# Attention stage of the raw Bass layer: order of the PE tiled matmuls, score buffering, and GpSimd step waits

A Trainium2 kernel in raw Bass, reviewed for correctness before it was run.

## The reference

~~~python
import numpy as np
import jax
import jax.numpy as jnp
def _softmax(x, axis=-1):
    return jax.nn.softmax(x, axis=axis)
def _gelu(x):
    return jax.nn.gelu(x, approximate=True)
def _silu(x):
    return jax.nn.silu(x)
def _sigmoid(x):
    return jax.nn.sigmoid(x)
def _layernorm(x, axis=-1, eps=1e-05):
    m = jnp.mean(x, axis=axis, keepdims=True)
    v = jnp.var(x, axis=axis, keepdims=True)
    return (x - m) / jnp.sqrt(v + eps)
def _scatter_add(tgt, idx, src, axis=0):
    return tgt.at[idx].add(src)
def _segment_sum(src, seg, n):
    return jax.ops.segment_sum(src, seg, n)
kernel_name = 'mk_prb_d1_jaxref_r4_b132f3'
def setup_inputs(seed: int=0):
    np.random.seed(seed)
    _w = jnp.asarray
    def _L0_attn_setup():
        import jax, jax.numpy as jnp
        import numpy as np
        B, S, HID = (4, 1024, 256)
        H, D = (16, 64)
        EPS = 1e-06
        def _phi(x):
            return jax.nn.elu(x) + 1.0
        key = jax.random.key(seed)
        ks = jax.random.split(key, 9)
        sc = 1.0 / np.sqrt(HID)
        return {'x': jax.random.normal(ks[0], (B, S, HID), jnp.float32), 'Wq': jax.random.normal(ks[1], (HID, H * D), jnp.float32) * sc, 'bq': jnp.zeros((H * D,), jnp.float32), 'Wk': jax.random.normal(ks[2], (HID, H * D), jnp.float32) * sc, 'bk': jnp.zeros((H * D,), jnp.float32), 'Wv': jax.random.normal(ks[3], (HID, H * D), jnp.float32) * sc, 'bv': jnp.zeros((H * D,), jnp.float32), 'Wo': jax.random.normal(ks[4], (H * D, HID), jnp.float32) * sc, 'bo': jnp.zeros((HID,), jnp.float32)}
    _L0_attn_in = _L0_attn_setup()
    def _L0_ffn_setup():
        import jax, jax.numpy as jnp
        import numpy as np
        D_MODEL = 256
        DEPTH = 8
        M = 2 ** DEPTH
        N_INTERNAL = M - 1
        B, T = (8, 1024)
        def _leaf_probs(gate):
            BT = gate.shape[0]
            lp = jnp.ones((BT, M), dtype=gate.dtype)
            for level in range(DEPTH):
                n = 2 ** level
                half = M // (2 * n)
                g = gate[:, n - 1:2 * n - 1]
                f = jnp.stack([1.0 - g, g], axis=-1)
                f = jnp.broadcast_to(f[..., None], (BT, n, 2, half))
                lp = lp * f.reshape(BT, M)
            return lp
        key = jax.random.key(seed)
        ks = jax.random.split(key, 7)
        x = jax.random.normal(ks[0], (B, T, D_MODEL), dtype=jnp.float32)
        Wq = jax.random.normal(ks[1], (D_MODEL, D_MODEL), dtype=jnp.float32) * 0.02
        routers = jax.random.normal(ks[2], (N_INTERNAL, D_MODEL), dtype=jnp.float32) * 0.02
        leaf_keys = jax.random.normal(ks[3], (M, D_MODEL), dtype=jnp.float32) * 0.02
        leaf_values = jax.random.normal(ks[4], (M, D_MODEL), dtype=jnp.float32) * 0.02
        Wout_w = jax.random.normal(ks[5], (D_MODEL, D_MODEL), dtype=jnp.float32) * 0.02
        Wout_b = jax.random.normal(ks[6], (D_MODEL,), dtype=jnp.float32) * 0.02
        return {'x': x, 'Wq': Wq, 'routers': routers, 'leaf_keys': leaf_keys, 'leaf_values': leaf_values, 'Wout_w': Wout_w, 'Wout_b': Wout_b}
    _L0_ffn_in = _L0_ffn_setup()
    _d = {'L0_attn_x': _L0_attn_in['x'], 'L0_attn_Wq': _L0_attn_in['Wq'], 'L0_attn_bq': _L0_attn_in['bq'], 'L0_attn_Wk': _L0_attn_in['Wk'], 'L0_attn_bk': _L0_attn_in['bk'], 'L0_attn_Wv': _L0_attn_in['Wv'], 'L0_attn_bv': _L0_attn_in['bv'], 'L0_attn_Wo': _L0_attn_in['Wo'], 'L0_attn_bo': _L0_attn_in['bo'], 'L0_ffn_Wq': _L0_ffn_in['Wq'], 'L0_ffn_routers': _L0_ffn_in['routers'], 'L0_ffn_leaf_keys': _L0_ffn_in['leaf_keys'], 'L0_ffn_leaf_values': _L0_ffn_in['leaf_values'], 'L0_ffn_Wout_w': _L0_ffn_in['Wout_w'], 'L0_ffn_Wout_b': _L0_ffn_in['Wout_b']}
    _x0 = _d['L0_attn_x']
    _d['L0_attn_x'] = jax.random.normal(jax.random.fold_in(jax.random.key(seed), 1), (4, 2048, 256), dtype=_x0.dtype)
    del _x0
    return _d
def reference(L0_attn_x, L0_attn_Wq, L0_attn_bq, L0_attn_Wk, L0_attn_bk, L0_attn_Wv, L0_attn_bv, L0_attn_Wo, L0_attn_bo, L0_ffn_Wq, L0_ffn_routers, L0_ffn_leaf_keys, L0_ffn_leaf_values, L0_ffn_Wout_w, L0_ffn_Wout_b):
    def _L0_attn_ref(x, Wq, bq, Wk, bk, Wv, bv, Wo, bo):
        import jax, jax.numpy as jnp
        import numpy as np
        B, S, HID = (4, 1024, 256)
        H, D = (16, 64)
        EPS = 1e-06
        def _phi(x):
            return jax.nn.elu(x) + 1.0
        bs, n, _ = x.shape
        Q = _phi((x @ Wq + bq).reshape(bs, n, H, D)).transpose(1, 0, 2, 3)
        K = _phi((x @ Wk + bk).reshape(bs, n, H, D)).transpose(1, 0, 2, 3)
        V = (x @ Wv + bv).reshape(bs, n, H, D).transpose(1, 0, 2, 3)
        KV0 = jnp.zeros((bs, H, D, D), x.dtype)
        Ks0 = jnp.zeros((bs, H, D), x.dtype)
        def step(carry, qkv):
            KV, Ks = carry
            qi, ki, vi = qkv
            KV = KV + jnp.einsum('bhd,bhe->bhde', ki, vi)
            Ks = Ks + ki
            num = jnp.einsum('bhd,bhde->bhe', qi, KV)
            den = jnp.einsum('bhd,bhd->bh', qi, Ks)
            return ((KV, Ks), num / (den[..., None] + EPS))
        _, out = jax.lax.scan(step, (KV0, Ks0), (Q, K, V))
        out = out.transpose(1, 0, 2, 3).reshape(bs, n, H * D)
        return out @ Wo + bo
    def _L0_ffn_ref(x, Wq, routers, leaf_keys, leaf_values, Wout_w, Wout_b):
        import jax, jax.numpy as jnp
        import numpy as np
        D_MODEL = 256
        DEPTH = 8
        M = 2 ** DEPTH
        N_INTERNAL = M - 1
        B, T = (8, 1024)
        def _leaf_probs(gate):
            BT = gate.shape[0]
            lp = jnp.ones((BT, M), dtype=gate.dtype)
            for level in range(DEPTH):
                n = 2 ** level
                half = M // (2 * n)
                g = gate[:, n - 1:2 * n - 1]
                f = jnp.stack([1.0 - g, g], axis=-1)
                f = jnp.broadcast_to(f[..., None], (BT, n, 2, half))
                lp = lp * f.reshape(BT, M)
            return lp
        Bv, Tv, d = x.shape
        q = jnp.einsum('btd,ed->bte', x, Wq)
        q_flat = q.reshape(Bv * Tv, d)
        gate = jax.nn.sigmoid(q_flat @ routers.T)
        leaf_prob = _leaf_probs(gate)
        ret = (leaf_prob @ leaf_values).reshape(Bv, Tv, d)
        return jnp.einsum('btd,ed->bte', ret, Wout_w) + Wout_b
    x = L0_attn_x
    xn = _layernorm(x, axis=-1)
    x = x + _L0_attn_ref(xn, L0_attn_Wq, L0_attn_bq, L0_attn_Wk, L0_attn_bk, L0_attn_Wv, L0_attn_bv, L0_attn_Wo, L0_attn_bo) + _L0_ffn_ref(xn, L0_ffn_Wq, L0_ffn_routers, L0_ffn_leaf_keys, L0_ffn_leaf_values, L0_ffn_Wout_w, L0_ffn_Wout_b)
    return x
_drawn_inputs = setup_inputs
def setup_inputs(seed=0):
    import zlib
    import numpy as np
    out = dict(_drawn_inputs(seed))
    spreads = {'L0_attn_bq': (0.0, 0.8),
     'L0_attn_bk': (0.0, 0.8),
     'L0_attn_bv': (0.0, 0.1),
     'L0_attn_bo': (0.0, 0.1)}
    factors = {'L0_attn_Wq': 6.16,
     'L0_attn_Wk': 3.405,
     'L0_ffn_Wq': 8.0,
     'L0_ffn_routers': 8.0,
     'L0_ffn_leaf_values': 8.0,
     'L0_ffn_Wout_w': 8.0,
     'L0_ffn_Wout_b': 2.793}
    for name, (base, spread) in spreads.items():
        noise = np.random.default_rng([zlib.crc32(name.encode()), seed]).standard_normal(out[name].shape)
        drawn = base * np.exp(spread * noise) if base else spread * noise
        out[name] = jnp.asarray(drawn.astype(out[name].dtype))
    for name, factor in factors.items():
        out[name] = (out[name] * factor).astype(out[name].dtype)
    return out
~~~

## The kernel before

This version failed with a data race:

~~~text
PsumBankConflict: PSUM bank conflict (core 0): PE WRITE(o_pair) and the earlier PE WRITE(o_pair) both use PSUM bank 5, partitions 0-31, and nothing orders them: the earlier instruction is PE instruction #154 and engine PE is only synchronized with PE instructions through #131. PSUM collision: two Tensor Engine matmuls from different row tiles (stationary operands at SBUF partitions 64 and 0, tiling mode 64x64) write the same PSUM bank quadrant (partitions 0-63 and 0-63) without ordering. The PE array runs different row tiles of one tiling mode concurrently; on trn2 this is NRT error 1004 (PSUM_COLLISION) at 4 or more fp32 columns per matmul and silently wrong sums at 1-2 columns. Order the two with a semaphore wait, or put them on different banks. (neuron-cc's scheduler fences such pairs, in a pass concourse does not run; Tile serializes the accesses to each PSUM bank.)
Prior Instruction I-7892 :  PE Matmult out=[dt.float32@o_pair_set+707:[[1024, 64], [1, 65]]] in=[dt.float32@snaps_set+29445:[[455, 64], [1, 65]], dt.float32@qT_set+65920:[[1024, 64], [1, 64]]] start_tensor_calc=False stop_tensor_calc=False tile_size=(64, 64) tile_position=(64, 0) 
Current Instruction I-7897 :  PE Matmult out=[dt.float32@o_pair_set+512:[[1024, 64], [1, 65]]] in=[dt.float32@v_aug_set+65:[[4160, 64], [1, 65]], dt.float32@aT_set+256:[[512, 64], [1, 64]]] start_tensor_calc=False stop_tensor_calc=True tile_size=(64, 64) tile_position=(0, 0) 
~~~

~~~python
from contextlib import ExitStack
import concourse.bass as bass
from concourse import mybir
ALU = mybir.AluOpType
ACT = mybir.ActivationFunctionType
F32 = mybir.dt.float32
F32R = mybir.dt.float32r
P = 128
HEADS, D = 16, 64
PAIRS = HEADS // 2
TOK = 512
CH = TOK // P
CHUNKS = TOK // D
AUG = D + 1
HALF = PAIRS // 2
EPS_ATTN = 1e-6
EPS_NORM = 1e-5
W0, W1, S0, S1, O0, O1 = range(6)
def unit_fills(g, p, blocks):
    n = g * PAIRS + p
    ahead = divmod(n + 2, PAIRS) if n + 2 < blocks * PAIRS else None
    more = g + 1 < blocks
    fills = []
    if ahead:
        fills.append((("K", ahead[1], ahead[0]), W0))
    fills.append((("oT", p, g), O0))
    if ahead:
        fills.append((("Q", ahead[1], ahead[0]), W1))
    if p == 0:
        fills += [(("V1", 0, g), S0), (("V1", 1, g), S1)]
    if p == 1:
        fills += [(("V1", 2, g), S0)]
    if p == 2:
        fills += [(("V1", 3, g), S0)]
        if more:
            fills += [(("xT", 0, g + 1), S1), (("xT", 1, g + 1), O1)]
    if p in (3, 4):
        fills += [(("leaf", p - 3, g), S0)]
        if more:
            fills += [(("V0", p - 3, g + 1), S1)]
    if p in (5, 6) and more:
        fills += [(("V0", p - 3, g + 1), S0), (("gate", p - 5, g + 1), S1)]
    if p == 7:
        fills += [(("y", 0, g), S0), (("y", 1, g), S1)]
    if ahead:
        fills.append((("kT", ahead[1], ahead[0]), W0))
    return fills
FIRST = [(("xT", 0, 0), W0), (("xT", 1, 0), W1), (("V0", 0, 0), O1), (("V0", 1, 0), W0), (("tree", 0, 0), W1),
         (("V0", 2, 0), O1), (("K", 0, 0), W0), (("V0", 3, 0), O1), (("Q", 0, 0), W1), (("tree", 1, 0), O0),
         (("gate", 0, 0), S0), (("gate", 1, 0), S1), (("kT", 0, 0), W0), (("K", 1, 0), W0), (("Q", 1, 0), W1),
         (("kT", 1, 0), W0)]
def attention_and_tree_layer(nc, x, Wq, bq, Wk, bk, Wv, bv, Wo, bo,
                             tree_Wq, routers, leaf_keys, leaf_values, Wout_w, Wout_b, out):
    batches, seq, hid = x.shape
    KT_ = hid // P
    PER_BATCH = seq // TOK
    BLOCKS = batches * PER_BATCH
    UNITS = BLOCKS * PAIRS
    inner = HEADS * D
    leaves = leaf_values.shape[0]
    nodes = routers.shape[0]
    depth = leaves.bit_length() - 1
    LT = leaves // P
    LEVEL_STEPS = 2 * depth + 1
    assert KT_ == 2 and LT == 2 and nodes == leaves - 1 and Wq.shape[1] == inner
    x_rows = x.rearrange("b (t c p) d -> (b t) p c d", c=CH, p=P)
    out_rows = out.rearrange("b (t c p) d -> (b t) p c d", c=CH, p=P)
    bank_of, count_of, uses = {}, {}, [0] * 6
    uses_before = {}
    def enter(fills):
        for name, bank in fills:
            uses[bank] += 1
            bank_of[name], count_of[name] = bank, uses[bank]
    enter(FIRST)
    for n in range(UNITS):
        uses_before[n] = list(uses)
        enter(unit_fills(n // PAIRS, n % PAIRS, BLOCKS))
    def is_first(n):
        return (n // PAIRS) % PER_BATCH == 0
    def is_last(n):
        return (n // PAIRS) % PER_BATCH == PER_BATCH - 1
    sums_after, total = {}, 0
    for n in range(UNITS):
        total += CHUNKS - (1 if is_last(n) else 0)
        sums_after[n] = total
    sums_after[-1] = 0
    with ExitStack() as ctx:
        def sb(name, shape, dt=F32):
            return ctx.enter_context(nc.sbuf_tensor(name, shape, dt))
        def sem(name):
            return ctx.enter_context(nc.semaphore(name))
        wq = sb("wq", [P, 2, KT_, inner], F32R)
        wk = sb("wk", [P, 2, KT_, inner], F32R)
        wv = sb("wv", [P, 2, KT_, inner], F32R)
        wo = sb("wo", [P, 2, PAIRS, hid], F32R)
        route = sb("route", [P, 2, KT_, leaves], F32R)
        tree_w = sb("tree_w", [P, 2, LT, hid], F32R)
        ident = sb("ident", [P, P])
        bias_rows = sb("bias_rows", [2 * PAIRS, P])
        neg_bias = sb("neg_bias", [P, 2 * PAIRS])
        bias_one = sb("bias_one", [P, 2 * PAIRS])
        bv_all = sb("bv_all", [P, inner])
        y_bias = sb("y_bias", [P, 2, hid])
        minus_half = sb("minus_half", [P, CH])
        x_in = sb("x_in", [P, 2, CH, hid])
        y_buf = sb("y_buf", [P, CH, hid])
        xn = sb("xn", [P, CH, hid])
        stats = sb("stats", [P, CH, 6])
        mean_var = sb("mean_var", [P, CH, 2])
        rstd = sb("rstd", [P, CH])
        xnT = sb("xnT", [P, 2, 2, KT_, TOK], F32R)
        v_aug = sb("v_aug", [P, 2, CH, 2 * HALF * AUG])
        ffn_tok = sb("ffn_tok", [P, CH * leaves * 2 + CH * leaves // 2])
        gate = ffn_tok[:, 0:CH * leaves].rearrange("p (c n) -> p c n", c=CH)
        leaf_even = ffn_tok[:, CH * leaves:2 * CH * leaves].rearrange("p (c n) -> p c n", c=CH)
        leaf_odd = ffn_tok[:, 2 * CH * leaves:].rearrange("p (c n) -> p c n", c=CH)
        leafT = sb("leafT", [P, 2, LT, TOK], F32R)
        kT = sb("kT", [P, 2, TOK])
        qT = sb("qT", [P, 2, TOK])
        ex = sb("ex", [P, 2, TOK])
        k_tok = sb("k_tok", [P, CH, P])
        aT = sb("aT", [P, 2, CH, D])
        snaps = sb("snaps", [P, CHUNKS - 1, AUG])
        state = sb("state", [P, 2, PAIRS, AUG])
        o_tok = sb("o_tok", [P, CH, P])
        den = sb("den", [P, 2, CH])
        rden = sb("rden", [P, 2, CH])
        with nc.sbuf_tensor("stage", [P, 4, KT_ * inner], F32) as stage:
            pass
        oT = sb("oT", [P, 2, PAIRS, TOK], F32R)
        def weight_halves(weights, staged, tiles, source):
            staged = staged.rearrange("p (t n) -> p t n", t=tiles)
            source = source.rearrange("(t p) n -> p t n", p=P)
            if tiles == KT_:
                at = [(slice(None), slice(None), slice(i * inner // 2, (i + 1) * inner // 2)) for i in range(2)]
            else:
                at = [(slice(None), slice(i * tiles // 2, (i + 1) * tiles // 2), slice(None)) for i in range(2)]
            return [(source[a], staged[a], weights[:, 0][a], weights[:, 1][a]) for a in at]
        halves = {}
        for j, (name, weights, tiles, source) in enumerate((("wv", wv, KT_, Wv), ("wk", wk, KT_, Wk),
                                                            ("wq", wq, KT_, Wq), ("wo", wo, PAIRS, Wo))):
            for i, parts in enumerate(weight_halves(weights, stage[:, j], tiles, source)):
                halves[f"{name}{i}"] = parts
        HI_ORDER = ["wv0", "wv1", "wk0", "wk1", "wq0", "wq1", "wo0", "wo1"]
        LO_VECTOR = ["wv0", "wk0", "wq0", "wo0", "wo1"]
        LO_POOL = ["wv1", "wk1", "wq1"]
        small = [ffn_tok[:, i * 2 * hid:(i + 1) * 2 * hid].rearrange("p (t n) -> p t n", t=2) for i in range(4)]
        routers_in, tree_wq_in, leaf_in, wout_in = small
        tree_cols = [xn[:, 0:2].rearrange("p c n -> p (c n)"), xn[:, 2:4].rearrange("p c n -> p (c n)"),
                     k_tok[:, :, :].rearrange("p c n -> p (c n)")]
        leafvT, woutT, routersT = [t.rearrange("p (t n) -> p t n", t=2) for t in tree_cols]
        def banks(name):
            return ctx.enter_context(nc.psum_tensor(name, [P, 2, 512], F32))
        w_pair, s_pair, o_pair, kv_pair = banks("w_pair"), banks("s_pair"), banks("o_pair"), banks("kv_pair")
        bank_at = [pair[:, i] for pair in (w_pair, s_pair, o_pair) for i in range(2)]
        def psum_of(name):
            return bank_at[bank_of[name]]
        loaded = {n: sem(f"{n}_loaded") for n in ("wv0", "wv1", "wk0", "wk1", "wq0", "wq1", "wo0", "wo1",
                                                  "small", "bias", "bv", "y_bias")}
        x_loaded = [sem("x0_loaded"), sem("x1_loaded")]
        x_consumed = sem("x_consumed")
        ident_ready = sem("ident_ready")
        consts_ready = sem("consts_ready")
        ones_ready = sem("ones_ready")
        split_hi = sem("split_hi")
        split_lo = sem("split_lo")
        split_lo_pool = sem("split_lo_pool")
        biasT_filled = sem("biasT_filled")
        bias_ready = sem("bias_ready")
        treeT_filled = sem("treeT_filled")
        treeT_ready = sem("treeT_ready")
        route_filled = sem("route_filled")
        route_hi = sem("route_hi")
        route_ready = sem("route_ready")
        pool_step = sem("pool_step")
        stats_step = sem("stats_step")
        moments_ready = sem("moments_ready")
        rstd_ready = sem("rstd_ready")
        xn_ready = sem("xn_ready")
        filled = [sem(f"bank{i}_filled") for i in range(6)]
        drained = [sem(f"bank{i}_drained") for i in range(6)]
        hi_ready = sem("hi_ready")
        relu_ready = sem("relu_ready")
        exp_ready = sem("exp_ready")
        s_filled = sem("s_filled")
        s_copied = sem("s_copied")
        a_masked = sem("a_masked")
        kv_filled = sem("kv_filled")
        sum_ready = sem("sum_ready")
        o_filled = sem("o_filled")
        den_step = sem("den_step")
        o_normed = sem("o_normed")
        oT_hi = sem("oT_hi")
        leaf_step = sem("leaf_step")
        y_stored = sem("y_stored")
        def passes(lhs, rhs):
            return ((lhs(0), rhs(0)), (lhs(0), rhs(1)), (lhs(1), rhs(0)))
        def split_low(eng, name, done):
            _, staged, hi, lo = halves[name]
            eng.wait_ge(split_hi, HI_ORDER.index(name) + 1)
            eng.tensor_tensor(lo, staged, hi.bitcast(F32), ALU.subtract).then_inc(done, 1)
        hi_count, his = {}, 0
        for name in [("xT", 0, 0), ("xT", 1, 0), ("tree", 0, 0), ("tree", 1, 0)] + \
                [f for n in range(UNITS) for f, _ in unit_fills(n // PAIRS, n % PAIRS, BLOCKS) if f[0] in ("xT", "leaf")]:
            his += 1
            hi_count[name] = his
        exp_order = [f for f, _ in FIRST if f[0] in "KQ"] + \
            [f for n in range(UNITS) for f, _ in unit_fills(n // PAIRS, n % PAIRS, BLOCKS) if f[0] in "KQ"]
        exp_count = {f: i + 1 for i, f in enumerate(exp_order)}
        block = ctx.enter_context(nc.Block())
        @block.sync
        def _(sp):
            sp.dma_start(x_in[:, 0], x_rows[0]).then_inc(x_loaded[0], 16)
            for i, b in enumerate((bq, bk)):
                sp.dma_start(bias_rows[i * PAIRS:(i + 1) * PAIRS, :],
                             b.rearrange("(r n) -> r n", n=P)).then_inc(loaded["bias"], 16)
            sp.wait_ge(consts_ready, 1)
            sp.dma_start(routers_in[:, 0], routers[0:P, :]).then_inc(loaded["small"], 16)
            sp.dma_start(routers_in[0:nodes - P, 1], routers[P:nodes, :]).then_inc(loaded["small"], 16)
            for dst, src in ((tree_wq_in, tree_Wq), (leaf_in, leaf_values), (wout_in, Wout_w)):
                sp.dma_start(dst, src.rearrange("(t p) n -> p t n", p=P)).then_inc(loaded["small"], 16)
            def load(name):
                source, staged, _, _ = halves[name]
                sp.dma_start(staged, source).then_inc(loaded[name], 16)
            load("wv0")
            load("wv1")
            sp.dma_start(bv_all[:, :], bv.partition_broadcast(P)).then_inc(loaded["bv"], 16)
            for name in ("wk0", "wk1", "wq0", "wq1"):
                load(name)
            sp.dma_start(x_in[:, 1], x_rows[1]).then_inc(x_loaded[1], 16)
            sp.dma_start(y_bias[:, 0], bo.partition_broadcast(P)).then_inc(loaded["y_bias"], 16)
            sp.dma_start(y_bias[:, 1], Wout_b.partition_broadcast(P)).then_inc(loaded["y_bias"], 16)
            load("wo0")
            load("wo1")
            for g in range(BLOCKS):
                if g + 2 < BLOCKS:
                    sp.wait_ge(x_consumed, g + 1)
                    sp.dma_start(x_in[:, g % 2], x_rows[g + 2]).then_inc(x_loaded[g % 2], 16)
                for i in range(2):
                    name = ("y", i, g)
                    sp.wait_ge(drained[bank_of[name]], count_of[name])
                    sp.dma_start(out_rows[g, :, 2 * i:2 * i + 2, :],
                                 y_buf[:, 2 * i:2 * i + 2, :]).then_inc(y_stored, 16)
            sp.wait_ge(y_stored, 32 * BLOCKS)
        @block.gpsimd
        def _(pool):
            pool.memset(routers_in[:, 1], 0.0).then_inc(consts_ready, 1)
            pool.memset(ident[:, :], 0.0).then_inc(pool_step, 1)
            pool.wait_ge(pool_step, 1)
            pool.affine_select(out=ident[:, :], in_=ident[:, :], compare_op=ALU.not_equal, fill=1.0, base=0,
                               pattern=[[-1, P]], channel_multiplier=1).then_inc(ident_ready, 1)
            pool.memset(minus_half[:, :], -0.5).then_inc(pool_step, 1)
            def ones(half):
                heads = v_aug[:, half].rearrange("p c (h e) -> p c h e", e=AUG)
                pool.memset(heads[:, :, :, D:AUG].rearrange("p c h e -> p c (h e)"), 1.0)\
                    .then_inc(ones_ready, 1)
            def inverse_deviation(g):
                pool.wait_ge(moments_ready, g + 1)
                pool.tensor_scalar(rstd[:, :], mean_var[:, :, 1], EPS_NORM, None, ALU.add).then_inc(rstd_ready, 1)
                pool.wait_ge(rstd_ready, 2 * g + 1)
                pool.tensor_tensor(rstd[:, :], rstd[:, :], minus_half[:, :], ALU.pow).then_inc(rstd_ready, 1)
            pool.wait_ge(pool_step, 2)
            inverse_deviation(0)
            ones(0)
            ones(1)
            for name in LO_POOL:
                split_low(pool, name, split_lo_pool)
            pool.wait_ge(loaded["y_bias"], 32)
            pool.tensor_tensor(y_bias[:, 0], y_bias[:, 0], y_bias[:, 1], ALU.add).then_inc(pool_step, 1)
            pool.wait_ge(pool_step, 3)
            def mask(n):
                pool.wait_ge(s_copied, n + 1)
                for a in range(2):
                    part = aT[a * D:(a + 1) * D].rearrange("p h c q -> p (h c) q")
                    pool.affine_select(out=part, in_=part, compare_op=ALU.is_ge, fill=0.0, base=0,
                                       pattern=[[0, 2 * CH], [1, D]], channel_multiplier=-1).then_inc(a_masked, 1)
                pool.wait_ge(a_masked, 2 * n + 2)
            def residual(g):
                if g:
                    pool.wait_ge(y_stored, 32 * g)
                pool.wait_ge(x_loaded[g % 2], 16 * (g // 2 + 1))
                pool.tensor_tensor(y_buf[:, :, :], x_in[:, g % 2],
                                   y_bias[:, 0].unsqueeze(1).to_broadcast([P, CH, hid]), ALU.add)\
                    .then_inc(x_consumed, 1)
            def gates(g):
                for i in range(2):
                    name = ("gate", i, g)
                    pool.wait_ge(drained[bank_of[name]], count_of[name])
                pool.tensor_scalar(gate, gate, 0.5, 0.5, ALU.mult, ALU.add).then_inc(leaf_step, 1)
            def level(l, g):
                n = 1 << l
                bufs = (leaf_even, leaf_odd)
                src, dst = bufs[l % 2], bufs[(l + 1) % 2]
                kids = dst[:, :, 0:2 * n].rearrange("p c (n k) -> p c n k", k=2)
                left, right = kids[:, :, :, 0], kids[:, :, :, 1]
                g_l = gate[:, :, n - 1:2 * n - 1]
                pool.wait_ge(leaf_step, g * LEVEL_STEPS + 2 * l + 1)
                if l == 0:
                    pool.tensor_copy(right, g_l).then_inc(leaf_step, 1)
                    pool.tensor_scalar(left, g_l, -1.0, 1.0, ALU.mult, ALU.add).then_inc(leaf_step, 1)
                    return
                pool.tensor_tensor(right, src[:, :, 0:n], g_l, ALU.mult).then_inc(leaf_step, 1)
                pool.wait_ge(leaf_step, g * LEVEL_STEPS + 2 * l + 2)
                pool.tensor_tensor(left, src[:, :, 0:n], right, ALU.subtract).then_inc(leaf_step, 1)
            FIRST_LEVELS = {0: range(0, 5), 1: range(5, 7), 2: range(7, depth)}
            mask(0)
            gates(0)
            for n in range(UNITS):
                g, p = divmod(n, PAIRS)
                if n + 1 < UNITS:
                    mask(n + 1)
                if p == 0:
                    if g + 1 < BLOCKS:
                        inverse_deviation(g + 1)
                    residual(g)
                if n in FIRST_LEVELS:
                    for l in FIRST_LEVELS[n]:
                        level(l, 0)
                if p == PAIRS - 1 and g + 1 < BLOCKS:
                    gates(g + 1)
                    for l in range(depth):
                        level(l, g + 1)
        @block.scalar
        def _(act):
            def split_high(name):
                _, staged, hi, _ = halves[name]
                act.wait_ge(loaded[name], 16)
                act.activation(hi, staged, ACT.Copy).then_inc(split_hi, 1)
            def high(name, dst, n_cols=TOK):
                act.wait_ge(filled[bank_of[name]], count_of[name])
                act.activation(dst, psum_of(name)[:, 0:n_cols], ACT.Copy).then_inc(hi_ready, 1)
            def exponential(name):
                kind, p, _ = name
                slot = 0 if kind == "K" else 1
                col = p + (PAIRS if kind == "K" else 0)
                act.wait_ge(filled[bank_of[name]], count_of[name])
                act.activation(ex[:, slot], psum_of(name), ACT.Relu, scale=-1.0, bias=neg_bias[:, col:col + 1])\
                   .then_inc(relu_ready, 1)
                act.wait_ge(relu_ready, exp_count[name])
                act.activation(ex[:, slot], ex[:, slot], ACT.Exp, scale=-1.0).then_inc(exp_ready, 1)
            def half_gates(name):
                i = name[1]
                act.wait_ge(filled[bank_of[name]], count_of[name])
                act.activation(gate[:, 2 * i:2 * i + 2, :].rearrange("p c n -> p (c n)"), psum_of(name),
                               ACT.Tanh, scale=0.5).then_inc(drained[bank_of[name]], 1)
            def copy_keys(name):
                act.wait_ge(filled[bank_of[name]], count_of[name])
                act.activation(k_tok[:, :, :].rearrange("p c n -> p (c n)"), psum_of(name), ACT.Copy)\
                   .then_inc(drained[bank_of[name]], 1)
            def high_of_output(name):
                _, p, g = name
                if g == 0 and p == 0:
                    act.wait_ge(split_lo, len(LO_VECTOR))
                    act.wait_ge(split_lo_pool, len(LO_POOL))
                act.wait_ge(filled[bank_of[name]], count_of[name])
                act.activation(oT[:, 0, p], psum_of(name), ACT.Copy).then_inc(oT_hi, 1)
            def copy_scores(n):
                act.wait_ge(s_filled, n + 1)
                act.activation(aT[:, :, :, :].rearrange("p h c q -> p h (c q)"), s_pair[:, :, 0:CH * D],
                               ACT.Copy).then_inc(s_copied, 1)
            def copy_tree(i, src, dst):
                act.wait_ge(treeT_filled, i + 1)
                act.activation(dst, src, ACT.Copy).then_inc(treeT_ready, 1)
            copy_tree(0, bank_at[S0], tree_cols[2])
            split_high("wv0")
            for t in range(KT_):
                high(("xT", t, 0), xnT[:, 0, 0, t])
            split_high("wv1")
            act.wait_ge(route_filled, 1)
            act.activation(route[:, 0].rearrange("p t n -> p (t n)"), kv_pair[:, 0], ACT.Copy).then_inc(route_hi, 1)
            copy_tree(1, bank_at[S1], tree_cols[0])
            copy_tree(2, bank_at[O0], tree_cols[1])
            split_high("wk0")
            split_high("wk1")
            high(("tree", 0, 0), tree_w[:, 0, 0], hid)
            split_high("wq0")
            split_high("wq1")
            act.wait_ge(bias_ready, 2)
            exponential(("K", 0, 0))
            exponential(("Q", 0, 0))
            high(("tree", 1, 0), tree_w[:, 0, 1], hid)
            for i in range(2):
                half_gates(("gate", i, 0))
            copy_keys(("kT", 0, 0))
            split_high("wo0")
            exponential(("K", 1, 0))
            copy_scores(0)
            split_high("wo1")
            exponential(("Q", 1, 0))
            copy_keys(("kT", 1, 0))
            for n in range(UNITS):
                if n + 1 < UNITS:
                    copy_scores(n + 1)
                for name, _ in unit_fills(n // PAIRS, n % PAIRS, BLOCKS):
                    kind, i, g = name
                    if kind in "KQ":
                        exponential(name)
                    elif kind == "oT":
                        high_of_output(name)
                    elif kind == "kT":
                        copy_keys(name)
                    elif kind == "xT":
                        high(name, xnT[:, g % 2, 0, i])
                    elif kind == "leaf":
                        high(name, leafT[:, 0, i])
                    elif kind == "gate":
                        half_gates(name)
        @block.vector
        def _(dve):
            def layer_norm(g):
                dve.wait_ge(x_loaded[g % 2], 16 * (g // 2 + 1))
                for c in range(CH):
                    dve.bn_stats(stats[:, c], x_in[:, g % 2, c]).then_inc(stats_step, 1)
                for c in range(CH):
                    dve.wait_ge(stats_step, g * CH + c + 1)
                    last = dve.bn_aggr(mean_var[:, c], stats[:, c])
                last.then_inc(moments_ready, 1)
            def normalise(g):
                dve.wait_ge(moments_ready, g + 1)
                dve.wait_ge(rstd_ready, 2 * g + 2)
                if g == 1:
                    dve.wait_ge(filled[bank_of["tree", 1, 0]], count_of["tree", 1, 0])
                for c in range(CH):
                    last = dve.tensor_scalar(xn[:, c], x_in[:, g % 2, c], mean_var[:, c, 0:1], rstd[:, c:c + 1],
                                             ALU.subtract, ALU.mult)
                last.then_inc(xn_ready, 1)
            def low(name, dst, hi, n_cols=TOK):
                dve.wait_ge(hi_ready, hi_count[name])
                dve.tensor_tensor(dst, psum_of(name)[:, 0:n_cols], hi.bitcast(F32), ALU.subtract)\
                   .then_inc(drained[bank_of[name]], 1)
            def phi(name):
                kind, p, _ = name
                slot, dst = (0, kT) if kind == "K" else (1, qT)
                col = p + (PAIRS if kind == "K" else 0)
                dve.wait_ge(exp_ready, exp_count[name])
                dve.scalar_tensor_tensor(out=dst[:, p % 2], in0=psum_of(name), scalar=bias_one[:, col:col + 1],
                                         in1=ex[:, slot], op0=ALU.add, op1=ALU.max)\
                   .then_inc(drained[bank_of[name]], 1)
            def values(name):
                half, c, _ = int(name[0][1]), name[1], name[2]
                n = 2 * HALF * D
                dst = v_aug[:, half, c].rearrange("p (h e) -> p h e", e=AUG)[:, :, 0:D]
                dve.wait_ge(filled[bank_of[name]], count_of[name])
                dve.tensor_tensor(dst, psum_of(name).rearrange("p (h e) -> p h e", e=D),
                                  bv_all[:, half * n:(half + 1) * n].rearrange("p (h e) -> p h e", e=D), ALU.add)\
                   .then_inc(drained[bank_of[name]], 1)
            def low_of_output(name):
                _, p, g = name
                dve.wait_ge(oT_hi, g * PAIRS + p + 1)
                dve.tensor_tensor(oT[:, 1, p], psum_of(name), oT[:, 0, p].bitcast(F32), ALU.subtract)\
                   .then_inc(drained[bank_of[name]], 1)
            def output(name):
                i = name[1]
                dve.wait_ge(x_consumed, name[2] + 1)
                dve.wait_ge(filled[bank_of[name]], count_of[name])
                dve.tensor_tensor(y_buf[:, 2 * i:2 * i + 2], psum_of(name).rearrange("p (c d) -> p c d", d=hid),
                                  y_buf[:, 2 * i:2 * i + 2], ALU.add)\
                   .then_inc(drained[bank_of[name]], 1)
            def norm(n):
                v = o_pair[:, :, 0:CH * AUG].rearrange("p h (c e) -> p h c e", e=AUG)
                dve.wait_ge(o_filled, n + 1)
                dve.tensor_scalar(den[:, :, :], v[:, :, :, D], EPS_ATTN, None, ALU.add).then_inc(den_step, 1)
                dve.wait_ge(den_step, 2 * n + 1)
                dve.reciprocal(rden[:, :, :], den[:, :, :]).then_inc(den_step, 1)
                dve.wait_ge(den_step, 2 * n + 2)
                dve.tensor_tensor(o_tok[:, :, :].rearrange("p c (h e) -> p h c e", e=D), v[:, :, :, 0:D],
                                  rden[:, :, :].unsqueeze(3).to_broadcast([P, 2, CH, D]), ALU.mult)\
                   .then_inc(o_normed, 1)
            def carry(n):
                g, p = divmod(n, PAIRS)
                done = sums_after[n - 1]
                dve.wait_ge(kv_filled, n + 1)
                for c in range(CHUNKS):
                    added = kv_pair[:, c % 2, (c // 2) * AUG:(c // 2 + 1) * AUG]
                    if c == CHUNKS - 1 and is_last(n):
                        return
                    dst = state[:, g % 2, p] if c == CHUNKS - 1 else snaps[:, c]
                    if c == 0 and is_first(n):
                        dve.tensor_copy(dst, added).then_inc(sum_ready, 1)
                        continue
                    if c:
                        dve.wait_ge(sum_ready, done + c)
                    so_far = state[:, (g - 1) % 2, p] if c == 0 else snaps[:, c - 1]
                    dve.tensor_tensor(dst, added, so_far, ALU.add).then_inc(sum_ready, 1)
            layer_norm(0)
            normalise(0)
            split_low(dve, "wv0", split_lo)
            dve.wait_ge(biasT_filled, 1)
            dve.tensor_scalar(neg_bias[:, :], kv_pair[:, 1, 0:2 * PAIRS], -1.0, None, ALU.mult).then_inc(bias_ready, 1)
            dve.tensor_scalar(bias_one[:, :], kv_pair[:, 1, 0:2 * PAIRS], 1.0, None, ALU.add).then_inc(bias_ready, 1)
            for t in range(KT_):
                low(("xT", t, 0), xnT[:, 0, 1, t], xnT[:, 0, 0, t])
            dve.wait_ge(route_hi, 1)
            dve.tensor_tensor(route[:, 1].rearrange("p t n -> p (t n)"), kv_pair[:, 0],
                              route[:, 0].bitcast(F32).rearrange("p t n -> p (t n)"), ALU.subtract)\
               .then_inc(route_ready, 1)
            dve.wait_ge(loaded["bv"], 16)
            values(("V0", 0, 0))
            values(("V0", 1, 0))
            split_low(dve, "wk0", split_lo)
            low(("tree", 0, 0), tree_w[:, 1, 0], tree_w[:, 0, 0], hid)
            values(("V0", 2, 0))
            split_low(dve, "wq0", split_lo)
            phi(("K", 0, 0))
            values(("V0", 3, 0))
            phi(("Q", 0, 0))
            low(("tree", 1, 0), tree_w[:, 1, 1], tree_w[:, 0, 1], hid)
            layer_norm(1)
            split_low(dve, "wo0", split_lo)
            phi(("K", 1, 0))
            split_low(dve, "wo1", split_lo)
            carry(0)
            phi(("Q", 1, 0))
            for n in range(UNITS):
                g, p = divmod(n, PAIRS)
                norm(n)
                if n + 1 < UNITS:
                    carry(n + 1)
                if p == PAIRS - 1 and g + 2 < BLOCKS:
                    layer_norm(g + 2)
                for name, _ in unit_fills(g, p, BLOCKS):
                    kind, i, b = name
                    if kind in "KQ":
                        phi(name)
                    elif kind == "oT":
                        low_of_output(name)
                    elif kind in ("V0", "V1"):
                        values(name)
                    elif kind == "xT":
                        low(name, xnT[:, b % 2, 1, i], xnT[:, b % 2, 0, i])
                    elif kind == "leaf":
                        low(name, leafT[:, 1, i], leafT[:, 0, i])
                    elif kind == "y":
                        output(name)
                if p == 0 and g + 1 < BLOCKS:
                    normalise(g + 1)
        @block.tensor
        def _(pe):
            def split_product(dst, lhs, rhs, tiles):
                steps = [s for t in range(tiles) for s in passes(lambda a, t=t: lhs(a, t), lambda a, t=t: rhs(a, t))]
                for i, (l, r) in enumerate(steps):
                    last = pe.matmul(dst, l, r, start=i == 0, stop=i == len(steps) - 1)
                return last
            Y_TILES = list(range(PAIRS, PAIRS + LT)) + list(range(PAIRS))
            def output_rows(dst, i, g):
                for c in (2 * i, 2 * i + 1):
                    cols = slice(c * P, (c + 1) * P)
                    for t in Y_TILES:
                        if c == 0 and t == PAIRS - 1:
                            pe.wait_ge(drained[bank_of["oT", t, g]], count_of["oT", t, g])
                        for j, (a, b) in enumerate(((0, 0), (0, 1), (1, 0))):
                            last = pe.matmul(dst[:, (c % 2) * hid:(c % 2 + 1) * hid],
                                             oT[:, a, t, cols] if t < PAIRS else leafT[:, a, t - PAIRS, cols],
                                             wo[:, b, t] if t < PAIRS else tree_w[:, b, t - PAIRS],
                                             start=t == Y_TILES[0] and j == 0, stop=t == Y_TILES[-1] and j == 2)
                return last
            def fill(name):
                kind, i, g = name
                bank, dst = bank_of[name], psum_of(name)
                if count_of[name] > 1:
                    pe.wait_ge(drained[bank], count_of[name] - 1)
                if kind in "KQ":
                    wt = wk if kind == "K" else wq
                    last = split_product(dst, lambda a, t: wt[:, a, t, i * P:(i + 1) * P],
                                         lambda a, t: xnT[:, g % 2, a, t], KT_)
                elif kind in ("V0", "V1"):
                    half, n = int(kind[1]), 2 * HALF * D
                    last = split_product(dst, lambda a, t: xnT[:, g % 2, a, t, i * P:(i + 1) * P],
                                         lambda a, t: wv[:, a, t, half * n:(half + 1) * n], KT_)
                elif kind in ("xT", "leaf"):
                    src = xn if kind == "xT" else leaf_even
                    for c in range(CH):
                        last = pe.transpose(dst[:, c * P:(c + 1) * P], src[:, c, i * P:(i + 1) * P], ident[:, :])
                elif kind == "gate":
                    for j in range(2):
                        c = 2 * i + j
                        last = split_product(dst[:, j * leaves:(j + 1) * leaves],
                                             lambda a, t: xnT[:, g % 2, a, t, c * P:(c + 1) * P],
                                             lambda a, t: route[:, a, t], KT_)
                elif kind == "tree":
                    for t in range(KT_):
                        last = pe.matmul(dst[:, 0:hid], leafvT[:, t, i * P:(i + 1) * P], woutT[:, t],
                                         start=t == 0, stop=t == KT_ - 1)
                elif kind == "kT":
                    for c in range(CH):
                        last = pe.transpose(dst[:, c * P:(c + 1) * P], kT[:, i % 2, c * P:(c + 1) * P], ident[:, :])
                elif kind == "oT":
                    for c in range(CH):
                        last = pe.transpose(dst[:, c * P:(c + 1) * P], o_tok[:, c], ident[:, :])
                else:
                    last = output_rows(dst, i, g)
                last.then_inc(filled[bank], 1)
            def until_drained(name):
                pe.wait_ge(drained[bank_of[name]], count_of[name])
            def rows_of(i):
                return slice(i * D, (i + 1) * D)
            def scores(n):
                p = n % PAIRS
                for t in range(CH):
                    for h in range(2):
                        for a in range(2):
                            at = slice(t * P + a * D, t * P + (a + 1) * D)
                            last = pe.matmul(s_pair[rows_of(a), h, t * D:(t + 1) * D], kT[rows_of(h), p % 2, at],
                                             qT[rows_of(h), p % 2, at], start=True, stop=True)
                last.then_inc(s_filled, 1)
            def outer_products(n):
                p = n % PAIRS
                half = p // HALF
                for t in range(CH):
                    for a in range(2):
                        for h in range(2):
                            off = (2 * (p % HALF) + h) * AUG
                            last = pe.matmul(kv_pair[rows_of(h), a, t * AUG:(t + 1) * AUG],
                                             k_tok[rows_of(a), t, rows_of(h)],
                                             v_aug[rows_of(a), half, t, off:off + AUG], start=True, stop=True)
                last.then_inc(kv_filled, 1)
            def from_state(n):
                g, p = divmod(n, PAIRS)
                for t in range(CH):
                    for h in range(2):
                        for a in range(2):
                            c = 2 * t + a
                            if c == 0 and is_first(n):
                                continue
                            before = state[rows_of(h), (g - 1) % 2, p] if c == 0 else snaps[rows_of(h), c - 1]
                            pe.matmul(o_pair[rows_of(a), h, t * AUG:(t + 1) * AUG],
                                      qT[rows_of(h), p % 2, t * P + a * D:t * P + (a + 1) * D], before,
                                      start=t == (1 if a == 0 and is_first(n) else 0), stop=False,
                                      skip_group_check=True)
            def from_chunk(n):
                p = n % PAIRS
                half = p // HALF
                for t in range(CH):
                    for h, a in ((0, 0), (1, 1), (1, 0), (0, 1)):
                        off = (2 * (p % HALF) + h) * AUG
                        last = pe.matmul(o_pair[rows_of(a), h, t * AUG:(t + 1) * AUG], aT[rows_of(a), h, t],
                                         v_aug[rows_of(a), half, t, off:off + AUG], start=False, stop=True,
                                         skip_group_check=True)
                last.then_inc(o_filled, 1)
            def tiled(n):
                g, p = divmod(n, PAIRS)
                before = uses_before.get(n)
                if n >= 0:
                    for bank in (O0, O1):
                        pe.wait_ge(drained[bank], before[bank])
                    if n:
                        pe.wait_ge(o_normed, n)
                    pe.wait_ge(sum_ready, sums_after[n])
                    from_state(n)
                    pe.wait_ge(a_masked, 2 * n + 2)
                    from_chunk(n)
                if n + 1 < UNITS:
                    nxt = n + 1
                    g1, p1 = divmod(nxt, PAIRS)
                    until_drained(("Q", p1, g1))
                    if n >= 0:
                        for bank in (S0, S1):
                            pe.wait_ge(drained[bank], before[bank])
                        pe.wait_ge(s_copied, n + 1)
                    else:
                        for i in range(2):
                            until_drained(("gate", i, 0))
                    scores(nxt)
                    if p1 in (0, HALF):
                        for c in range(CH):
                            until_drained((f"V{p1 // HALF}", c, g1))
                    until_drained(("kT", p1, g1))
                    outer_products(nxt)
            pe.wait_ge(ident_ready, 1)
            pe.wait_ge(loaded["bias"], 32)
            pe.transpose(kv_pair[:, 1, 0:2 * PAIRS], bias_rows[:, :], ident[0:2 * PAIRS, 0:2 * PAIRS])\
              .then_inc(biasT_filled, 1)
            pe.wait_ge(loaded["small"], 80)
            for src, dst in ((routers_in, bank_at[S0]), (leaf_in, bank_at[S1]), (wout_in, bank_at[O0])):
                v = dst.rearrange("p (t n) -> p t n", t=2)
                for i in range(2):
                    for j in range(2):
                        last = pe.transpose(v[:, i, j * P:(j + 1) * P], src[:, j, i * P:(i + 1) * P], ident[:, :])
                last.then_inc(treeT_filled, 1)
            pe.wait_ge(xn_ready, 1)
            fill(("xT", 0, 0))
            fill(("xT", 1, 0))
            pe.wait_ge(treeT_ready, 1)
            for i in range(KT_):
                for t in range(KT_):
                    last = pe.matmul(kv_pair[:, 0, i * leaves:(i + 1) * leaves], tree_wq_in[:, t, i * P:(i + 1) * P],
                                     routersT[:, t], start=t == 0, stop=t == KT_ - 1)
            last.then_inc(route_filled, 1)
            pe.wait_ge(split_lo, LO_VECTOR.index("wv0") + 1)
            until_drained(("xT", 0, 0))
            until_drained(("xT", 1, 0))
            fill(("V0", 0, 0))
            fill(("V0", 1, 0))
            pe.wait_ge(treeT_ready, 3)
            fill(("tree", 0, 0))
            fill(("V0", 2, 0))
            pe.wait_ge(split_lo, LO_VECTOR.index("wk0") + 1)
            fill(("K", 0, 0))
            fill(("V0", 3, 0))
            pe.wait_ge(split_lo, LO_VECTOR.index("wq0") + 1)
            fill(("Q", 0, 0))
            fill(("tree", 1, 0))
            pe.wait_ge(route_ready, 1)
            fill(("gate", 0, 0))
            fill(("gate", 1, 0))
            until_drained(("K", 0, 0))
            fill(("kT", 0, 0))
            fill(("K", 1, 0))
            pe.wait_ge(ones_ready, 2)
            pe.wait_ge(bias_ready, 2)
            tiled(-1)
            fill(("Q", 1, 0))
            until_drained(("K", 1, 0))
            fill(("kT", 1, 0))
            pe.wait_ge(split_lo_pool, len(LO_POOL))
            pe.wait_ge(split_lo, len(LO_VECTOR))
            for n in range(UNITS):
                tiled(n)
                for name, bank in unit_fills(n // PAIRS, n % PAIRS, BLOCKS):
                    kind, i, g = name
                    if bank in (S0, S1) and n + 1 < UNITS:
                        pe.wait_ge(s_copied, n + 2)
                    if bank in (O0, O1):
                        pe.wait_ge(o_normed, n + 1)
                    if kind == "xT":
                        pe.wait_ge(xn_ready, g + 1)
                    if kind == "V0" and i == 0:
                        for t in range(KT_):
                            until_drained(("xT", t, g))
                    if kind == "leaf" and i == 0:
                        pe.wait_ge(leaf_step, (g + 1) * LEVEL_STEPS)
                    if kind == "y" and i == 0:
                        for t in range(LT):
                            until_drained(("leaf", t, g))
                    if kind == "kT":
                        until_drained(("K", i, g))
                    fill(name)
_INS = ['L0_attn_x', 'L0_attn_Wq', 'L0_attn_bq', 'L0_attn_Wk', 'L0_attn_bk', 'L0_attn_Wv', 'L0_attn_bv',
        'L0_attn_Wo', 'L0_attn_bo', 'L0_ffn_Wq', 'L0_ffn_routers', 'L0_ffn_leaf_keys', 'L0_ffn_leaf_values',
        'L0_ffn_Wout_w', 'L0_ffn_Wout_b']
def kernel(**inputs):
    import numpy as _np
    import concourse.bacc as _bacc
    from concourse import mybir as _mybir
    from concourse.bass_utils import run_bass_kernel_spmd as _run
    nc = _bacc.Bacc("TRN2", target_bir_lowering=False, num_devices=1)
    arrays, args = {}, []
    for name in _INS:
        a = _np.ascontiguousarray(inputs[name])
        arrays[f"in_{name}_dram"] = a
        args.append(nc.dram_tensor(f"in_{name}_dram", a.shape, _mybir.dt.from_np(a.dtype), kind="ExternalInput").ap())
    shape = inputs['L0_attn_x'].shape
    out = nc.dram_tensor("out_dram", shape, _mybir.dt.float32, kind="ExternalOutput").ap()
    attention_and_tree_layer(nc, *args, out)
    r = _run(nc, [arrays], core_ids=[0])
    return r.results[0]["out_dram"]
~~~

## The change

Each head pair accumulates its output in `o_pair` from two sets of 64x64 matmuls: one against the running state and one against the masked in-chunk scores. The change puts a semaphore, `o_begun`, between the two sets, because they reach the same bank quadrants from different row tiles. The next unit's scores are issued in the gap so that the PE has work while it waits, and `aT` gets a second slot so that ACT and GpSimd can prepare those scores while the current ones are still needed. GpSimd also waits for its own residual, gate and tree-level steps before it moves on.

~~~diff
--- before.py
+++ after.py
@@ -118,9 +118,9 @@
         kT = sb("kT", [P, 2, TOK])
         qT = sb("qT", [P, 2, TOK])
         ex = sb("ex", [P, 2, TOK])
         k_tok = sb("k_tok", [P, CH, P])
-        aT = sb("aT", [P, 2, CH, D])
+        aT = sb("aT", [P, 2, 2, CH, D])
         snaps = sb("snaps", [P, CHUNKS - 1, AUG])
         state = sb("state", [P, 2, PAIRS, AUG])
         o_tok = sb("o_tok", [P, CH, P])
         den = sb("den", [P, 2, CH])
@@ -186,8 +186,9 @@
         s_copied = sem("s_copied")
         a_masked = sem("a_masked")
         kv_filled = sem("kv_filled")
         sum_ready = sem("sum_ready")
+        o_begun = sem("o_begun")
         o_filled = sem("o_filled")
         den_step = sem("den_step")
         o_normed = sem("o_normed")
         oT_hi = sem("oT_hi")
@@ -270,9 +271,9 @@
             pool.wait_ge(pool_step, 3)
             def mask(n):
                 pool.wait_ge(s_copied, n + 1)
                 for a in range(2):
-                    part = aT[a * D:(a + 1) * D].rearrange("p h c q -> p (h c) q")
+                    part = aT[a * D:(a + 1) * D, n % 2].rearrange("p h c q -> p (h c) q")
                     pool.affine_select(out=part, in_=part, compare_op=ALU.is_ge, fill=0.0, base=0,
                                        pattern=[[0, 2 * CH], [1, D]], channel_multiplier=-1).then_inc(a_masked, 1)
                 pool.wait_ge(a_masked, 2 * n + 2)
             def residual(g):
@@ -304,23 +305,27 @@
                 pool.tensor_tensor(left, src[:, :, 0:n], right, ALU.subtract).then_inc(leaf_step, 1)
             FIRST_LEVELS = {0: range(0, 5), 1: range(5, 7), 2: range(7, depth)}
             mask(0)
             gates(0)
+            pool.wait_ge(leaf_step, 1)
             for n in range(UNITS):
                 g, p = divmod(n, PAIRS)
                 if n + 1 < UNITS:
                     mask(n + 1)
                 if p == 0:
                     if g + 1 < BLOCKS:
                         inverse_deviation(g + 1)
                     residual(g)
+                    pool.wait_ge(x_consumed, g + 1)
                 if n in FIRST_LEVELS:
                     for l in FIRST_LEVELS[n]:
                         level(l, 0)
+                    pool.wait_ge(leaf_step, 2 * FIRST_LEVELS[n][-1] + 3)
                 if p == PAIRS - 1 and g + 1 < BLOCKS:
                     gates(g + 1)
                     for l in range(depth):
                         level(l, g + 1)
+                    pool.wait_ge(leaf_step, (g + 2) * LEVEL_STEPS)
         @block.scalar
         def _(act):
             def split_high(name):
                 _, staged, hi, _ = halves[name]
@@ -355,9 +360,9 @@
                 act.wait_ge(filled[bank_of[name]], count_of[name])
                 act.activation(oT[:, 0, p], psum_of(name), ACT.Copy).then_inc(oT_hi, 1)
             def copy_scores(n):
                 act.wait_ge(s_filled, n + 1)
-                act.activation(aT[:, :, :, :].rearrange("p h c q -> p h (c q)"), s_pair[:, :, 0:CH * D],
+                act.activation(aT[:, n % 2].rearrange("p h c q -> p h (c q)"), s_pair[:, :, 0:CH * D],
                                ACT.Copy).then_inc(s_copied, 1)
             def copy_tree(i, src, dst):
                 act.wait_ge(treeT_filled, i + 1)
                 act.activation(dst, src, ACT.Copy).then_inc(treeT_ready, 1)
@@ -622,19 +627,20 @@
                             c = 2 * t + a
                             if c == 0 and is_first(n):
                                 continue
                             before = state[rows_of(h), (g - 1) % 2, p] if c == 0 else snaps[rows_of(h), c - 1]
-                            pe.matmul(o_pair[rows_of(a), h, t * AUG:(t + 1) * AUG],
-                                      qT[rows_of(h), p % 2, t * P + a * D:t * P + (a + 1) * D], before,
-                                      start=t == (1 if a == 0 and is_first(n) else 0), stop=False,
-                                      skip_group_check=True)
+                            last = pe.matmul(o_pair[rows_of(a), h, t * AUG:(t + 1) * AUG],
+                                             qT[rows_of(h), p % 2, t * P + a * D:t * P + (a + 1) * D], before,
+                                             start=t == (1 if a == 0 and is_first(n) else 0), stop=False,
+                                             skip_group_check=True)
+                last.then_inc(o_begun, 1)
             def from_chunk(n):
                 p = n % PAIRS
                 half = p // HALF
                 for t in range(CH):
                     for h, a in ((0, 0), (1, 1), (1, 0), (0, 1)):
                         off = (2 * (p % HALF) + h) * AUG
-                        last = pe.matmul(o_pair[rows_of(a), h, t * AUG:(t + 1) * AUG], aT[rows_of(a), h, t],
+                        last = pe.matmul(o_pair[rows_of(a), h, t * AUG:(t + 1) * AUG], aT[rows_of(a), n % 2, h, t],
                                          v_aug[rows_of(a), half, t, off:off + AUG], start=False, stop=True,
                                          skip_group_check=True)
                 last.then_inc(o_filled, 1)
             def tiled(n):
@@ -646,10 +652,8 @@
                     if n:
                         pe.wait_ge(o_normed, n)
                     pe.wait_ge(sum_ready, sums_after[n])
                     from_state(n)
-                    pe.wait_ge(a_masked, 2 * n + 2)
-                    from_chunk(n)
                 if n + 1 < UNITS:
                     nxt = n + 1
                     g1, p1 = divmod(nxt, PAIRS)
                     until_drained(("Q", p1, g1))
@@ -660,8 +664,13 @@
                     else:
                         for i in range(2):
                             until_drained(("gate", i, 0))
                     scores(nxt)
+                if n >= 0:
+                    pe.wait_ge(o_begun, n + 1)
+                    pe.wait_ge(a_masked, 2 * n + 2)
+                    from_chunk(n)
+                if n + 1 < UNITS:
                     if p1 in (0, HALF):
                         for c in range(CH):
                             until_drained((f"V{p1 // HALF}", c, g1))
                     until_drained(("kT", p1, g1))
~~~

## The check

The check is the build for the chip, then a run in the instruction-level simulator with its race detector on. The run must end, and the outputs must be finite and agree with the reference within bounds. The ways it can end:

A. it passes
B. a data race: two accesses to the same memory (SBUF, PSUM or DRAM) that nothing orders, a PSUM bank conflict among them
C. a semaphore race: a wait that different increments can meet, or an increment or clear that is not ordered with a wait and can change what the wait sees
D. deadlock or hang: instructions wait on each other for ever, whether the build finds the cycle, the simulator stops, or the run times out
E. NaN or inf turns up in an output or on the way
F. wrong values: finite, but they differ from the reference by more than the check allows
G. a read of memory that was never written or still holds another tile's data, or an access out of bounds
H. the build refuses the kernel: no space, an operand or instruction that the hardware rules do not allow, or a check of the builder such as low-precision accumulation
I. the chip stops the program with an error

## The review, before the run

**Row tiles in PSUM (highest risk).**
- `from_state` writes bank h, partitions of a, from row tile h. `from_chunk` writes the same bank and partitions from row tile a. They clash when h differs from a, which is the reported pair.
- `last.then_inc(o_begun, 1)` sits on the final state matmul, and `pe.wait_ge(o_begun, n + 1)` precedes `from_chunk(n)`. There is one increment per unit, so the count is exact. Matmuls complete in program order (Trainium skill, "TensorE: Matmul & The Clock Gate"), so one increment covers the set.
- Inside `from_chunk`, bank 0 gets row tile 0 on partitions 0-63 and row tile 64 on 64-127. These are different quadrants, and bank 1 is alike.
- `scores` uses bank h from row tile h, and `outer_products` uses bank a from row tile a. Both are clean.
- `from_state(n+1)` against `from_chunk(n)` is ordered by `o_normed`.

**Scores moved ahead of `from_chunk(n)`.**
- `scores(n+1)` still waits for the Q drain, for S0/S1 at `before[bank]`, and for `s_copied >= n+1`. It writes only `s_pair`, so it does not touch the open `o_pair` sums.
- kT for unit n+1 is covered by `until_drained(("K", i, g))` before its transpose, one unit earlier.

**`aT` slots.** `copy_scores(n+1)` overwrites the slot read by `from_chunk(n-1)`. It waits for `s_filled >= n+2`, raised by `scores(n+1)`, which follows `from_chunk(n-1)` on PE. `mask(n-1)` on that slot is closed by `a_masked >= 2n`. ACT, GpSimd and PE all index `n % 2`.

**Written bits.**
- With `start` only at t=0, the bank's bits are cleared on that a's two quadrants. Later t overwrite and `from_chunk` adds.
- For the first block of a batch with a=0, t=1 carries the start. That leaves t=0 clear, so `from_chunk` overwrites it.

**Deadlock.**
- PE `tiled(n)` needs `carry(n)` and `norm(n-1)` (DVE trip n-1), and `mask(n)` (GpSimd trip n-1, fed by ACT trip n-1). ACT trip n opens with `copy_scores(n+1)`, which needs only `from_state(n)` and older drains.
- In the last unit both guarded blocks are skipped, so `p1` and `g1` are not used.

**GpSimd counts.**
- `leaf_step` is 1 after gates, then 2 per level. The waits are 11, 15 and 17 for block 0, then `(g+2)*17`; all match.
- `x_consumed >= g+1` follows its own increment.

**Reuse of other buffers.**
- `snaps`: `carry(n+1)` follows `norm(n)`, which waits for `o_filled`.
- `kv_pair`: `outer_products(n+1)` follows `sums_after[n]`. The skipped last sum of a batch is counted as 7.
- `k_tok`: the next key copy waits for a fill issued after `outer_products(n+1)`.
- `v_aug` half 0 is refilled from p=3, after `from_chunk` of p=3. Half 1 is refilled from p=0, after p=7.
- `gate` is rewritten at p=5, after a leaf fill that waited for `leaf_step`. `leaf_even` is rewritten after p=7's mask, which follows the leaf transposes on PE.
- `x_in` is reloaded after `x_consumed`, by which time `normalise(g)` is done. `y_buf` waits for `y_stored >= 32*g`.
- `oT` aliases `stage`; its first write waits for both low-split counts.

**Space.** The tensors sum to about 208,300 bytes per partition with the larger `aT`, against about 212,990 usable (Trainium skill, "SBUF — State Buffer").

**Numerics.** phi as a max, tanh gates, the three-pass split, level order and mask direction agree with the reference.

**Least trust.** The steady state after `from_chunk(0)` deserves the least. The earlier version stopped there, so the O0/O1 hand-over between matmuls, `norm` and transposes, and the block turn, rest on reading alone. Every pair traced has a wait.

Chances: A 74, B 11, C 2, D 3, E 1, F 4, G 2, H 2, I 1.
Forecast: A.

## The result

The version passed the check. It also gave the right result on a Trainium2 chip.

## Why

**The pair that failed.** The earlier run decides the main point. Its message names a state matmul at `o_pair_set+707` with `tile_position=(64, 0)`: 707 is 512 + 3·65, so bank h=1, t=3, a=0. The second is `o_pair_set+512` with `tile_position=(0, 0)`: h=1, t=0, a=0 of `from_chunk`. They write the same bank and the same partitions 0-63, from row tile h=1 in one set and row tile a=0 in the other.

The only wait between the two sets was `pe.wait_ge(a_masked, 2 * n + 2)`. It depends on scores, their copy and the mask, and never on `from_state(n)`.

**What orders it now.** `last.then_inc(o_begun, 1)` sits on the last state matmul (t=3, h=1, a=1), one after the matmul named in the message. `pe.wait_ge(o_begun, n + 1)` stands before `from_chunk(n)`. There is one increment per unit, so after unit n the count is n + 1. The increment covers the earlier matmuls because PE matmuls complete in program order. Put on a matmul before the one named in the message, it would leave that one unordered again (not run).

Inside `from_chunk` no second wait is needed: in both banks, partitions 0-63 come from row tile 0 and partitions 64-127 from row tile 64. `scores` and `outer_products` each use one row tile per bank.

**The moved scores.** `scores(n+1)` now stands between the two sets. It writes only `s_pair`, so the open sums and written bits in `o_pair` are untouched. Its waits (the Q drain, `before[bank]` for S0 and S1, `s_copied` at n + 1) are all met by work of trip n-1 or earlier on the other engines (for n = 0, before their loops). None needs `from_chunk(n)`, so no cycle arises.

**The second `aT` slot.** Because the scores moved, `copy_scores(n+1)` can run before `from_chunk(n)`. With the old single slot it could overwrite what `from_chunk(n)` reads (not run).

With `n % 2` used by ACT, GpSimd and PE alike, the next write to the slot after `mask(n)` is by `copy_scores(n+2)`. That waits for `scores(n+2)`, which PE issues after `from_chunk(n)`. An engine that indexed the other slot would fill, mask or read the wrong scores (not run).

**Accumulation.** `start` is true at t=0, or at t=1 for a=0 in a batch's first block, where the t=0 matmul is skipped. It clears the bits of the whole bank on the written quadrants. Later columns overwrite, then `from_chunk` adds, or overwrites in the skipped place.

**GpSimd waits.** `leaf_step` is 1 after `gates(0)` and rises by 2 per level: 11, 15 and 17 for the three `FIRST_LEVELS` groups, which is what `2 * FIRST_LEVELS[n][-1] + 3` gives. Later blocks end at `(g + 2) * LEVEL_STEPS`. A value one too high would stop GpSimd for good (not run).

**Not settled.** The earlier version lacked the GpSimd waits but stopped at the PSUM conflict, so no run shows whether they were needed. No run keeps the old position of the scores with `o_begun` added, so any gain from the overlap is not shown either.

## On a chip

A simulator pass leaves open whether real timing meets an unordered PSUM access that the race detector did not report, and what written bits an earlier kernel left behind; the Trainium skill's page "PSUM — Partial Sum Buffer" says that collisions raise an error and that the bits persist between kernels. In the code, the wait on `o_begun` and a `start` in each bank half of every unit answer both for the two matmul sets in `o_pair`. The result states a right answer on a Trainium2 chip, but not over how many runs.

## The review in hindsight

The forecast was right. The deciding step was to compare row tiles per bank and partition half for both matmul sets ("They clash when h differs from a") and then to check that `o_begun` covers the whole first set and that `from_chunk` has no such clash within itself.

The second step that mattered was the reuse distance of `aT`: the copy into a slot waits for scores that PE issues after the last reader of that slot. The deadlock trace of the moved `scores(n+1)` addressed the other risk of the move, and the `leaf_step` totals of 11, 15 and 17 were worked out rather than assumed.

One thin place is the numerics, settled in a single sentence without working. Another is that the review counted the new GpSimd waits but did not say which accesses they order. Neither changed the outcome.

## What to carry to other kernels

When two sets of tiled matmuls accumulate into the same PSUM bank, list for each bank and quadrant which row tile writes it in each set. Where the row tile changes within one tiling mode, put a wait on the completion of the earlier set's last matmul or an explicit drain between them, or use different banks; issue order on PE alone was reported as a conflict here. When work is moved into the gap that such a wait opens, check again every buffer whose reuse was safe only because of the old order, and add a slot or a wait where a producer can now overtake a reader, then check the reuse of each slot as well.
